# Two-chain code selection for the weight quantiser on the vector engine, with retimed piece handling and a later wait for the adapter products on the tensor engine

A Trainium2 kernel in raw Bass, reviewed for correctness before it was run.

## The reference

~~~python
import numpy as np
import jax
import jax.numpy as jnp
def _softmax(x, axis=-1):
    return jax.nn.softmax(x, axis=axis)
def _gelu(x):
    return jax.nn.gelu(x, approximate=True)
def _silu(x):
    return jax.nn.silu(x)
def _sigmoid(x):
    return jax.nn.sigmoid(x)
def _layernorm(x, axis=-1, eps=1e-05):
    m = jnp.mean(x, axis=axis, keepdims=True)
    v = jnp.var(x, axis=axis, keepdims=True)
    return (x - m) / jnp.sqrt(v + eps)
def _scatter_add(tgt, idx, src, axis=0):
    return tgt.at[idx].add(src)
def _segment_sum(src, seg, n):
    return jax.ops.segment_sum(src, seg, n)
kernel_name = 'mk_cond_resid_d2_seqx_r4_99b236'
def setup_inputs(seed: int=0):
    np.random.seed(seed)
    _w = jnp.asarray
    def _rec_inputs():
        import jax
        import jax.numpy as jnp
        _rk = jax.random.key(seed)
        x = 7.22e-05 + 1 * jax.random.normal(jax.random.fold_in(_rk, 1), (32, 64, 1024), jnp.float32)
        _lenS = 64 - jax.random.randint(jax.random.fold_in(_rk, 7), (32,), 0, max(1, 64 // 4) + 1, jnp.int32)
        _lenS2 = 64 - jax.random.randint(jax.random.fold_in(_rk, 8), (32,), 0, max(1, 64 // 4) + 1, jnp.int32)
        itok_B_2_6 = jax.random.randint(jax.random.fold_in(_rk, 11), (32,), 2, 7, jnp.int32)
        condB_codebook = -0.0625 + 0.715345 * jax.random.normal(jax.random.fold_in(_rk, 12), (32,), jnp.float32)
        return (x, itok_B_2_6, condB_codebook)
    x, itok_B_2_6, condB_codebook = _rec_inputs()
    def _L0_cond_setup():
        import jax, jax.numpy as jnp
        import numpy as np
        B, N, H, F = (4, 128, 1024, 2752)
        L, R, RANK = (1, 16, 16)
        SCALE = 0.5
        key = jax.random.key(seed)
        ks = jax.random.split(key, 12)
        nrm = lambda k, shape, fan: jax.random.normal(k, shape, jnp.float32) * fan ** (-0.5)
        inp = {'x': jax.random.normal(ks[0], (B, N, H), jnp.float32), 'W_gate': nrm(ks[1], (F, H), H), 'W_up': nrm(ks[2], (F, H), H), 'W_down': nrm(ks[3], (H, F), F), 'A_gate': nrm(ks[4], (L, R, RANK, H), H), 'B_gate': nrm(ks[5], (L, R, F, RANK), RANK), 'A_up': nrm(ks[6], (L, R, RANK, H), H), 'B_up': nrm(ks[7], (L, R, F, RANK), RANK), 'A_down': nrm(ks[8], (L, R, RANK, F), F), 'B_down': nrm(ks[9], (L, R, H, RANK), RANK), 'lora_indices': jax.random.randint(ks[10], (B,), 0, R), 'layer_idx': 0}
        return inp
    _L0_cond_all = _L0_cond_setup()
    _L0_cond_in = {k: v for k, v in _L0_cond_all.items() if k in ('W_gate', 'W_up', 'W_down', 'A_gate', 'B_gate', 'A_up', 'B_up', 'A_down', 'B_down')}
    del _L0_cond_all
    def _L1_cond_setup():
        import jax, jax.numpy as jnp
        import numpy as np
        GROUP = 128
        LORA_ALPHA = 32.0
        LORA_RANK = 64
        key = jax.random.key(seed)
        k1, k2, k3, k4 = jax.random.split(key, 4)
        O, I = (1024, 1024)
        x = jax.random.normal(k1, (4, 512, I), dtype=jnp.float32)
        weight = jax.random.normal(k2, (O, I), dtype=jnp.float32) * 0.02
        wg = weight.reshape(O, I // GROUP, GROUP)
        scale_log = jnp.log(jnp.clip(jnp.max(jnp.abs(wg), axis=2, keepdims=True), 1e-05))
        codebook = jnp.array([-1.0, -0.25, 0.0, 1.0], dtype=jnp.float32)
        lora_A = jax.random.normal(k3, (LORA_RANK, I), dtype=jnp.float32) * 0.02
        lora_B = jax.random.normal(k4, (O, LORA_RANK), dtype=jnp.float32) * 0.02
        return {'x': x, 'weight': weight, 'scale_log': scale_log, 'codebook': codebook, 'lora_A': lora_A, 'lora_B': lora_B}
    _L1_cond_all = _L1_cond_setup()
    _L1_cond_in = {k: v for k, v in _L1_cond_all.items() if k in ('weight', 'scale_log', 'lora_A', 'lora_B')}
    del _L1_cond_all
    return {'x': x, 'itok_B_2_6': itok_B_2_6, 'condB_codebook': condB_codebook, 'L0_cond_W_gate': _L0_cond_in['W_gate'], 'L0_cond_W_up': _L0_cond_in['W_up'], 'L0_cond_W_down': _L0_cond_in['W_down'], 'L0_cond_A_gate': _L0_cond_in['A_gate'], 'L0_cond_B_gate': _L0_cond_in['B_gate'], 'L0_cond_A_up': _L0_cond_in['A_up'], 'L0_cond_B_up': _L0_cond_in['B_up'], 'L0_cond_A_down': _L0_cond_in['A_down'], 'L0_cond_B_down': _L0_cond_in['B_down'], 'L1_cond_weight': _L1_cond_in['weight'], 'L1_cond_scale_log': _L1_cond_in['scale_log'], 'L1_cond_lora_A': _L1_cond_in['lora_A'], 'L1_cond_lora_B': _L1_cond_in['lora_B']}
def reference(x, itok_B_2_6, condB_codebook, L0_cond_W_gate, L0_cond_W_up, L0_cond_W_down, L0_cond_A_gate, L0_cond_B_gate, L0_cond_A_up, L0_cond_B_up, L0_cond_A_down, L0_cond_B_down, L1_cond_weight, L1_cond_scale_log, L1_cond_lora_A, L1_cond_lora_B):
    import jax
    import jax.numpy as jnp
    def _L0_cond_ref(x, W_gate, W_up, W_down, A_gate, B_gate, A_up, B_up, A_down, B_down, lora_indices, layer_idx):
        import jax, jax.numpy as jnp
        import numpy as np
        B, N, H, F = (4, 128, 1024, 2752)
        L, R, RANK = (1, 16, 16)
        SCALE = 0.5
        def lora_add(base, inp, A, B):
            Ab = A[layer_idx][lora_indices]
            Bb = B[layer_idx][lora_indices]
            t = jnp.einsum('bri,bni->bnr', Ab, inp)
            return base + jnp.einsum('bor,bnr->bno', Bb, t) * SCALE
        gate = lora_add(jnp.einsum('bnh,fh->bnf', x, W_gate), x, A_gate, B_gate)
        up = lora_add(jnp.einsum('bnh,fh->bnf', x, W_up), x, A_up, B_up)
        act = jax.nn.silu(gate) * up
        down = lora_add(jnp.einsum('bnf,hf->bnh', act, W_down), act, A_down, B_down)
        return down
    def _L1_cond_ref(x, weight, scale_log, codebook, lora_A, lora_B):
        import jax, jax.numpy as jnp
        import numpy as np
        GROUP = 128
        LORA_ALPHA = 32.0
        LORA_RANK = 64
        O, I = weight.shape
        lora_delta = lora_B @ lora_A * (LORA_ALPHA / LORA_RANK)
        cb = codebook / jnp.clip(jnp.max(jnp.abs(codebook)), 1e-08)
        scale = jnp.exp(scale_log)
        wg = (weight + lora_delta).reshape(O, I // GROUP, GROUP)
        normalized = wg / scale
        thresholds = (cb[:-1] + cb[1:]) * 0.5
        idx = jnp.searchsorted(thresholds, normalized, side='left')
        quantized = cb[idx]
        w = jax.lax.stop_gradient(quantized - normalized) + normalized
        w_q = (w * scale).reshape(O, I)
        w_eff = w_q + lora_delta
        return x @ w_eff.T
    x = x + _L0_cond_ref(x, L0_cond_W_gate, L0_cond_W_up, L0_cond_W_down, L0_cond_A_gate, L0_cond_B_gate, L0_cond_A_up, L0_cond_B_up, L0_cond_A_down, L0_cond_B_down, itok_B_2_6, 0)
    x = x + _L1_cond_ref(x, L1_cond_weight, L1_cond_scale_log, condB_codebook, L1_cond_lora_A, L1_cond_lora_B)
    return x
_drawn_inputs = setup_inputs
def setup_inputs(seed=0):
    import zlib
    import numpy as np
    out = dict(_drawn_inputs(seed))
    spreads = {}
    factors = {}
    for name, (base, spread) in spreads.items():
        noise = np.random.default_rng([zlib.crc32(name.encode()), seed]).standard_normal(out[name].shape)
        drawn = base * np.exp(spread * noise) if base else spread * noise
        out[name] = jnp.asarray(drawn.astype(out[name].dtype))
    for name, factor in factors.items():
        out[name] = (out[name] * factor).astype(out[name].dtype)
    return out
~~~

## The kernel before

This version passed the check below.

Parts that the change does not touch are left out, as marked.

~~~python
import concourse.bass as bass
from concourse import mybir
from contextlib import ExitStack
F32 = mybir.dt.float32
F32R = mybir.dt.float32r
I32 = mybir.dt.int32
U8 = mybir.dt.uint8
ALU = mybir.AluOpType
ACT = mybir.ActivationFunctionType
AX = mybir.AxisListType
P = 128
BATCH, SEQ, H = 32, 64, 1024
F = 2752
RANK, NADAPT = 16, 16
LRANK = 64
NCODE = 32
TG = 512
NG = BATCH * SEQ // TG
BG = TG // SEQ
NPAIR = BG // 2
KT = H // P
NT = F // P
FREST = F - NT * P
FT = NT + 1
FC = 3
HT = H // P
UNIT = KT * P
U_A, U_P = 0, 2
U_M = U_P + 2 * NT
U_AD = U_M + 1
U_D = U_AD + FC
U_FFN = U_D + FC * HT
SLOTS = 4
LN_B = FT + HT
PIECES = [(256 * i, 256) for i in range(5)] + [(1280, 384), (1664, 384)]
QCOLS = sum(w for _, w in PIECES)
QW = max(w for _, w in PIECES)
NQ = len(PIECES) * NG
assert QCOLS * NG == KT * H and U_FFN % SLOTS == 0
NPIECE = len(PIECES)
BUFFERS = 2
QSTEPS = 4 + 2 * (NCODE - 1) + 4
HALF = float(0.5)
LOG2E = 1.4426950408889634
LN2_HI, LN2_LO = 0.693359375, -2.12194440e-4
EXP_POLY = [1.9875691500e-4, 1.3981999507e-3, 8.3334519073e-3, 4.1665795894e-2, 1.6666665459e-1,
            5.0000001201e-1]
ROUND = 12582912.0
def build(nc, x_in, idx_in, code_in, w_in, agu_in, bgu_in, ad_in, bd_in, qw_in, slog_in, qa_in, qb_in,
          mask_gu_in, mask_d_in, out):
    ctx = ExitStack()
    with ctx:
        def sb(name, shape, dt=F32):
            return ctx.enter_context(nc.sbuf_tensor(name, shape, dt))
        def sem(name):
            return ctx.enter_context(nc.semaphore(name))
        def dram(name, shape):
            return nc.dram_tensor(name, shape, F32, kind="Internal").ap()
        agu_g = dram("agu_gathered", [NG, 2, P, 2, 4, KT * RANK])
        bgu_g = dram("bgu_gathered", [NG, FT, 2 * RANK, NPAIR, 2 * P])
# ... lines 61 to 70 left out
        w_lo = sb("w_lo", [P, SLOTS, UNIT], F32R)
        w_raw = sb("w_raw", [P, 2, UNIT])
        b_raw = sb("b_raw", [3 * 2 * RANK, NPAIR, 2 * P])
        b_stack = sb("b_stack", [3 * 2 * RANK, NPAIR, 2 * P], F32R)
        t_gu = sb("t_gu", [3 * 2 * RANK, 2, NPAIR, P], F32R)
        t_d = sb("t_d", [3 * 2 * RANK, NPAIR, P], F32R)
        t_masked = sb("t_masked", [P, TG])
        t_rounded = sb("t_rounded", [P, TG], F32R)
        mask_gu = sb("mask_gu", [P, TG // 2])
        mask_d = sb("mask_d", [P, TG])
        gated = sb("gated", [P, 2, TG])
        x1 = sb("x1", [P, 2, TG])
        x_raw = sb("x_raw", [P, 2, TG])
        q_w = sb("q_w", [P, QW])
        q_scale = sb("q_scale", [P, QW])
        q_recip = sb("q_recip", [P, QW])
        q_delta = sb("q_delta", [P, QW])
        q_acc = sb("q_acc", [P, QW])
        q_mask = sb("q_mask", [P, 3, QW], U8)
        q_a = sb("q_a", [LRANK, P])
        q_b = sb("q_b", [LRANK, QW])
        code = sb("code", [P, NCODE])
        small = sb("small", [P, NCODE])
        amax = sb("amax", [P, 1])
        thr = sb("thr", [P, NCODE + 1])
        idx_raw = sb("idx_raw", [1, BATCH], I32)
        idx_f = sb("idx_f", [1, 2, BATCH])
        idx = sb("idx", [1, BATCH], I32)
        def f32(ap):
            return ap.bitcast(F32)
        def bank(name):
            return ctx.enter_context(nc.psum_tensor(name, [P, TG], F32))
        gate_ps = [bank("gate_ps0"), bank("gate_ps1")]
        up_ps = [bank("up_ps0"), bank("up_ps1")]
        t_ps = bank("t_ps")
        out_ps = [bank("out_ps0"), bank("out_ps1")]
        q_ps = bank("q_ps")
        code_ps = q_ps[:, QW:QW + NCODE]
        idx_loaded, code_loaded, masks_loaded = sem("idx_loaded"), sem("code_loaded"), sem("masks_loaded")
        slog_loaded, scale_stored = sem("slog_loaded"), sem("scale_stored")
# ... lines 111 to 119 left out
        t_masked_s, t_rounded_s, t_rest_s = sem("t_masked_s"), sem("t_rounded_s"), sem("t_rest_s")
        t_hi_placed, t_lo_placed = sem("t_hi_placed"), sem("t_lo_placed")
        xsum_done = sem("xsum_done")
        x1_stored, x1_free = sem("x1_stored"), sem("x1_free")
        unit_done, x_used, delta_done = sem("unit_done"), sem("x_used"), sem("delta_done")
        q_step, weff_stored, piece_stored = sem("q_step"), sem("weff_stored"), sem("piece_stored")
        setup_step, idx_ready, code_ready, scale_ready = (sem("setup_step"), sem("idx_ready"),
                                                          sem("code_ready"), sem("scale_ready"))
        def loop(engine, end):
            return nc.Fori(0, end, engines=[engine.engine], hint_back_edge=True)
        block = ctx.enter_context(nc.Block())
        @block.sync
        def _(sp):
            def wait(semaphore, value):
                sp.wait_ge(semaphore, value)
                sp.nop(nofuse=True)
            def load_unit(c, half, src):
                if half is not None:
                    wait(w_split, half * 2 + (c - 1))
                sp.dma_start(w_raw[:, c % 2, :], src).then_inc(w_loaded[c % 2], 16)
            def a_gu(g, s):
                return agu_g[bass.ds(g, 1), s, :, :, :, :].rearrange("a p m b n -> (a p) (m b n)")
            def a_d(g, s):
                return ad_g[bass.ds(g, 1), s, :, :, :].rearrange("a p b n -> (a p) (b n)")
            def w_eff(o):
                return weff_d[:, :, o * P:(o + 1) * P]
            def load_x(m, j, src):
                if not isinstance(m, int) or m >= 2:
                    wait(x_split, m - 1)
                sp.dma_start(x_raw[:, j % 2, :], src[:, j, :]).then_inc(x_loaded[j % 2], 16)
            def load_b(n, src, width):
                wait(b_split, n + 1)
                for c in range(3):
                    sp.dma_start(b_raw[32 * c:32 * c + 32, :, 0:width], src).then_inc(b_loaded, 16)
            def adapter(g, b):
                return bass.ds(sp.value_load(idx[0:1, bass.ds(g * BG + b, 1)], min_val=0, max_val=NADAPT - 1), 1)
# ... lines 156 to 189 left out
            def ffn(g, last):
                half = g * (U_FFN // 2)
                def before(c):
                    if 5 <= c <= 5 + 2 * NT and c % 2 == 1:
                        q = (c - 5) // 2
# ... lines 195 to 245 left out
            def wait_w_eff(o):
                after = sum(at % H >= (o + 1) * P for at, _ in PIECES[-2:])
                wait(weff_stored, 16 * (NQ - after))
            def second(g, last):
                half = NG * (U_FFN // 2) + g * (HT // 2)
# ... lines 251 to 264 left out
            with loop(sp, NG - 1) as g:
                ffn(g, False)
            ffn(NG - 1, True)
            with loop(sp, NG - 1) as g:
                second(g, False)
            second(NG - 1, True)
        @block.gpsimd
        def _(pool):
            def wait(semaphore, value):
                pool.wait_ge(semaphore, value)
                pool.nop(nofuse=True)
            pool.sem_inc(x1_free, BUFFERS)
            pool.sem_inc(piece_stored, 1)
            pool.dma_start(code[:, :], code_in[0:1, :].to_broadcast([P, NCODE])).then_inc(code_loaded, 16)
            pool.dma_start(q_scale[:, 0:KT * H // P], slog_in).then_inc(slog_loaded, 16)
            pool.dma_start(mask_gu[:, :], mask_gu_in).then_inc(masks_loaded, 16)
# ... lines 281 to 287 left out
            def load_piece(g, i):
                at, width = PIECES[i]
                pos = bass.ds(g * QCOLS + at, width)
                pool.dma_start(q_a[:, :], qa_in[:, bass.ds(g * 8 + at // 256, 1), :].rearrange("r a n -> r (a n)")).then_inc(q_loaded, 16)
                pool.dma_start(q_b[:, 0:width], qb_in[:, at:at + width]).then_inc(q_loaded, 16)
                pool.dma_start(q_w[:, 0:width], qw_in[:, pos]).then_inc(q_loaded, 16)
                for r, buffer in ((1, q_recip), (0, q_scale)):
                    pool.dma_start(buffer[:, 0:width], scale_row[r:r + 1, pos].to_broadcast([P, width])).then_inc(q_loaded, 16)
            def store_x1(n, j, dst):
                wait(evac_done, n + 1 + BUFFERS)
                pool.dma_start(dst, x1[:, j % 2, :]).then_inc(x1_stored, 16)
                wait(x1_stored, n * 16 + 16)
                pool.sem_inc(x1_free, 1)
            def piece(g, last, i):
                n, (at, width) = g * NPIECE + i, PIECES[i]
                wait(q_step, n * QSTEPS + (QSTEPS + 1))
                if i + 1 < NPIECE:
                    load_piece(g, i + 1)
                elif not last:
                    load_piece(g + 1, 0)
                pool.dma_start(weff_flat[:, bass.ds(g * QCOLS + at, width)], q_acc[:, 0:width]).then_inc(weff_stored, 16)
                wait(weff_stored, n * 16 + 16)
                pool.sem_inc(piece_stored, 1)
            def ffn(g, last):
                for i in range(5):
                    piece(g, last, i)
                for j in range(HT):
                    store_x1(g * HT + j, j, x1_d[bass.ds(g, 1), :, j, :].rearrange("a p n -> (a p) n"))
                    if j % 4 == 2:
                        piece(g, last, 5 + j // 4)
            def second(g):
                for o in range(HT):
                    store_x1(NG * HT + g * HT + o, o, out[bass.ds(g, 1), o, :, :].rearrange("a p n -> (a p) n"))
            load_piece(0, 0)
            with loop(pool, NG - 1) as g:
                ffn(g, False)
            ffn(NG - 1, True)
            with loop(pool, NG) as g:
                second(g)
            wait(x1_stored, 16 * 2 * NG * HT)
        @block.scalar
        def _(act):
            def copy(dst, src):
                return nc.scalar.activation(dst, src, ACT.Copy)
            def round_unit(c, half):
                act.wait_ge(w_loaded[c % 2], 16 * (half + (c // 2 + 1)))
                copy(w_hi[:, c % SLOTS, :], w_raw[:, c % 2, :]).then_inc(w_rounded, 1)
            def round_x(m, j, half, evac):
                act.wait_ge(x_loaded[j % 2], 16 * (half + (j // 2 + 1)))
                if evac:
                    act.wait_ge(evac_done, m - KT + 1 + BUFFERS)
                return copy(x_hi[:, j:j + 1, :] if isinstance(j, int) else x_hi[:, j, :], x_raw[:, j % 2:j % 2 + 1, :])
            def round_b(n, width):
                act.wait_ge(b_loaded, n * 48 + 48)
                copy(b_stack[:, :, 0:width], b_raw[:, :, 0:width]).then_inc(b_rounded, 1)
            def place_t(n, half_rows, dst):
                act.wait_ge(t_masked_s, n + 1)
# ... lines 345 to 347 left out
                for c, m, p in parts:
                    rows = slice(32 * (2 * m + p), 32 * (2 * m + p) + 32)
                    last = copy(dst(slice(32 * c, 32 * c + 32), m, p), f32(t_source(rows, half_rows, m, p)))
                last.then_inc(t_hi_placed, 1)
            def t_source(rows, both_sets, m, p):
                if both_sets:
                    return t_rounded[rows, :].rearrange("r (s p n) -> r s p n", s=2, p=2)[:, :, p, :]
                return t_rounded[rows, (2 * m + p) * P:(2 * m + p + 1) * P]
            def gu_dst(rows, m, p):
                return t_gu[rows, m, :, :].rearrange("r (s p) n -> r s p n", s=2)[:, :, p, :]
            def d_dst(rows, m, p):
                return t_d[rows, 2 * m + p, :]
            def silu_pair(q, k):
                act.wait_ge(act_split, q + 1)
# ... lines 362 to 422 left out
            def second(g, last):
                base, half = NG * U_FFN + g * HT, NG * (U_FFN // 2) + g * (HT // 2)
                m = (NG + 1) * KT + g * KT
                for v in range(HT):
                    if v == HT - 1 and not last:
                        for k in range(KT - 1):
                            act.wait_ge(x_used, g * (KT - 1) + (k + 1))
                            round_x(m + k, k, (NG + 1) * 4 + g * 4, True).then_inc(x_rounded, 1)
                    act.wait_ge(unit_done, base + (v + 1))
                    if v == HT - 1 and not last:
                        round_x(m + v, v, (NG + 1) * 4 + g * 4, True).then_inc(x_rounded, 1)
                    if v < HT - SLOTS or not last:
                        round_unit(SLOTS + v, half)
# ... lines 436 to 441 left out
        def _(dve):
# ... lines 443 to 460 left out
            def split_unit(c, u):
                dve.wait_ge(w_rounded, u + 1)
                nc.vector.tensor_tensor(w_lo[:, c % SLOTS, :], w_raw[:, c % 2, :], f32(w_hi[:, c % SLOTS, :]),
                                        ALU.subtract).then_inc(w_split, 1)
            def split_x(m, j, at):
                dve.wait_ge(x_rounded, m + 1)
                nc.vector.tensor_tensor(x_lo[:, at, :], x_raw[:, j % 2:j % 2 + 1, :], f32(x_hi[:, at, :]),
                                        ALU.subtract).then_inc(x_split, 1)
            def split_b(n, width):
                rows = slice(2 * RANK, 4 * RANK)
                dve.wait_ge(b_rounded, n + 1)
                nc.vector.tensor_tensor(b_stack[rows, :, 0:width], b_raw[rows, :, 0:width],
                                        f32(b_stack[rows, :, 0:width]), ALU.subtract).then_inc(b_split, 1)
            for j in range(2):
                split_x(j, j, slice(j, j + 1))
# ... lines 476 to 501 left out
            for make in chain:
                n += 1
                step(n, make())
            nc.vector.tensor_copy(code_ps, code[:, :]).then_inc(code_ready, 1)
            dve.wait_ge(slog_loaded, 16)
            w = KT * H // P
            sx, sn, sr, sp_ = q_scale[:, 0:w], q_scale[:, w:2 * w], q_scale[:, 2 * w:3 * w], q_scale[:, 3 * w:4 * w]
            s1, s2 = q_w[:, 0:w], q_w[:, w:2 * w]
            STT = nc.vector.scalar_tensor_tensor
            chain = [
                lambda: nc.vector.tensor_scalar(sx, sx, -110.0, 92.0, ALU.max, ALU.min),
                lambda: nc.vector.tensor_scalar(sn, sx, LOG2E, None, ALU.mult),
                lambda: nc.vector.tensor_scalar(sn, sn, ROUND, ROUND, ALU.add, ALU.subtract),
                lambda: STT(sr, sn, -LN2_HI, sx, ALU.mult, ALU.add),
                lambda: STT(sr, sn, -LN2_LO, sr, ALU.mult, ALU.add),
                lambda: nc.vector.tensor_scalar(sp_, sr, EXP_POLY[0], EXP_POLY[1], ALU.mult, ALU.add),
            ]
            for coef in EXP_POLY[2:]:
                chain.append(lambda: nc.vector.tensor_tensor(sp_, sp_, sr, ALU.mult))
                chain.append(lambda c=coef: nc.vector.tensor_scalar(sp_, sp_, c, None, ALU.add))
            chain += [
                lambda: nc.vector.tensor_tensor(sp_, sp_, sr, ALU.mult),
                lambda: nc.vector.tensor_tensor(sp_, sp_, sr, ALU.mult),
                lambda: nc.vector.tensor_tensor(sp_, sp_, sr, ALU.add),
                lambda: nc.vector.tensor_scalar(sp_, sp_, 1.0, None, ALU.add),
                lambda: nc.vector.tensor_scalar(s1, sn, 0.5, None, ALU.mult),
                lambda: nc.vector.tensor_scalar(s1, s1, ROUND, ROUND, ALU.add, ALU.subtract),
                lambda: nc.vector.tensor_tensor(s2, sn, s1, ALU.subtract),
                lambda: nc.vector.tensor_scalar(s1.bitcast(I32), s1, 127.0, 8388608.0, ALU.add, ALU.mult),
                lambda: nc.vector.tensor_scalar(s2.bitcast(I32), s2, 127.0, 8388608.0, ALU.add, ALU.mult),
                lambda: nc.vector.tensor_tensor(sp_, sp_, s1, ALU.mult),
            ]
            for make in chain:
                n += 1
                step(n, make())
            step(n + 1, nc.vector.tensor_tensor(sx, sp_, s2, ALU.mult))
            nc.vector.reciprocal(q_recip[:, 0:w], sx).then_inc(scale_ready, 1)
            def piece_steps(n, width):
                delta, w, acc = q_delta[:, 0:width], q_w[:, 0:width], q_acc[:, 0:width]
                steps = []
                def add(make, after=None, before=None):
                    at = len(steps)
                    need = at if after is None else after
                    def run():
                        if before:
                            before()
                        if need > 0:
                            dve.wait_ge(q_step, n * QSTEPS + (need + 1))
                        make().then_inc(q_step, 1)
                    steps.append(run)
                def inputs():
                    dve.wait_ge(q_loaded, n * 80 + 80)
                    dve.wait_ge(delta_done, n + 1)
                add(lambda: nc.vector.tensor_scalar(delta, q_ps[:, 0:width], HALF, None, ALU.mult), before=inputs)
                add(lambda: nc.vector.tensor_tensor(w, w, delta, ALU.add))
                add(lambda: nc.vector.tensor_tensor(w, w, q_recip[:, 0:width], ALU.mult))
                add(lambda: nc.vector.tensor_copy(acc, code[:, 0:1].to_broadcast([P, width])), after=0,
                    before=lambda: dve.wait_ge(piece_stored, n + 1))
                def above(i):
                    add(lambda: nc.vector.tensor_scalar(q_mask[:, i % 3, 0:width], w, thr[:, i + 1:i + 2], None,
                                                        ALU.is_gt))
                def last_mask(at):
                    dve.wait_ge(q_step, n * QSTEPS + (at + 1))
                    dve.nop(nofuse=True)
                def take(i):
                    at = len(steps)
                    add(lambda: nc.vector.copy_predicated(acc, q_mask[:, i % 3, 0:width],
                                                          code_ps[:, i + 1:i + 2].to_broadcast([P, width])),
                        after=0, before=(lambda: last_mask(at)) if i == NCODE - 2 else None)
                above(0)
                for i in range(NCODE - 1):
                    if i + 1 < NCODE - 1:
                        above(i + 1)
                    take(i)
                add(lambda: nc.vector.tensor_tensor(acc, acc, w, ALU.subtract))
                add(lambda: nc.vector.tensor_tensor(acc, acc, w, ALU.add))
                add(lambda: nc.vector.tensor_tensor(acc, acc, q_scale[:, 0:width], ALU.mult))
                add(lambda: nc.vector.tensor_tensor(acc, acc, delta, ALU.add))
                assert len(steps) == QSTEPS
                return steps
            def share(steps, k, of):
                for run in steps[QSTEPS * k // of:QSTEPS * (k + 1) // of]:
                    run()
            def place_t(n, mask, src, dst, pairs):
                nc.vector.tensor_tensor(t_masked[:, :].rearrange("p (a n) -> p a n", a=pairs),
                                        t_ps[:, :].rearrange("p (a n) -> p a n", a=pairs), mask,
                                        ALU.mult).then_inc(t_masked_s, 1)
                dve.wait_ge(t_rounded_s, n + 1)
                nc.vector.tensor_tensor(t_masked[:, :], t_masked[:, :], f32(t_rounded[:, :]),
                                        ALU.subtract).then_inc(t_rest_s, 1)
                dve.wait_ge(t_rest_s, n + 1)
                for m in range(2):
                    for p in range(2):
                        rows = slice(32 * (2 * m + p), 32 * (2 * m + p) + 32)
                        last = nc.vector.tensor_copy(dst(m, p), src(rows, m, p))
                last.then_inc(t_lo_placed, 1)
            LO = slice(4 * RANK, 6 * RANK)
            def place_gu(g):
                place_t(2 * g, mask_gu[:, :].rearrange("p (a n) -> p a n", a=1).to_broadcast([P, 2, TG // 2]),
                        lambda rows, m, p: t_masked[rows, :].rearrange("r (s p n) -> r s p n", s=2, p=2)[:, :, p, :],
                        lambda m, p: t_gu[LO, m, :, :].rearrange("r (s p) n -> r s p n", s=2)[:, :, p, :], 2)
# ... lines 603 to 606 left out
            def product(q, k):
                dve.wait_ge(silu_done, q + 1)
                nc.vector.tensor_tensor(gated[:, k % 2, :], gated[:, k % 2, :], up_ps[k % 2][:, :],
                                        ALU.mult).then_inc(prod_done, 1)
            def split_act(q, k, at):
                dve.wait_ge(act_rounded, q + 1)
                nc.vector.tensor_tensor(act_lo[:, at, :], gated[:, k % 2:k % 2 + 1, :], f32(act_hi[:, at, :]),
                                        ALU.subtract).then_inc(act_split, 1)
            def residual(n, j, at):
                dve.wait_ge(x1_free, n + 1)
                nc.vector.tensor_tensor(x1[:, j % 2:j % 2 + 1, :], f32(x_hi[:, at, :]), f32(x_lo[:, at, :]),
                                        ALU.add).then_inc(xsum_done, 1)
            def evacuate(n, j):
                dve.wait_ge(xsum_done, n + 1)
                nc.vector.tensor_tensor(x1[:, j % 2, :], x1[:, j % 2, :], out_ps[j % 2][:, :],
                                        ALU.add).then_inc(evac_done, 1)
            dve.wait_ge(masks_loaded, 32)
            def ffn(g):
# ... lines 625 to 629 left out
                done(1)
                split_b(g * LN_B, 2 * P)
                place_gu(g)
                split_unit(5, base + 5)
                with loop(dve, 5) as i:
                    steps = piece_steps(g * NPIECE + i, 256)
                    for k in range(8):
                        dve.wait_ge(unit_done, base + i * 8 + (3 + k))
                        if k % 2 == 1:
                            q = i * 4 + k // 2
                            product(g * FT + q, k // 2)
                            split_b(g * LN_B + q + 1, 2 * P)
                            split_act(g * FT + q, k // 2, bass.ds(q, 1))
                        split_unit(6 + k, base + i * 8 + (6 + k))
                        if k >= 2:
                            share(steps, k - 2, 6)
                done(42)
                split_unit(46, base + 46)
                done(43)
                product(g * FT + 20, 0)
                split_b(g * LN_B + 21, 2 * P)
                split_act(g * FT + 20, 0, slice(20, 21))
                split_unit(47, base + 47)
# ... lines 653 to 661 left out
                    done(v)
                    split_unit(v + 4, base + v + 4)
                done(47)
                place_d(g)
                split_unit(51, base + 51)
                with loop(dve, 2) as it:
                    steps = piece_steps(g * NPIECE + it + 5, PIECES[5][1])
                    for k in range(12):
                        j = it * 4 + k // 3
                        if k % 3 == 2:
                            residual(g * HT + j, k // 3, bass.ds(j, 1))
                        dve.wait_ge(unit_done, base + it * 12 + (U_D + 1 + k))
                        if k % 3 == 0:
                            split_b(g * LN_B + FT + j, P)
                        if k % 3 == 2:
                            evacuate(g * HT + j, k // 3)
                            split_x((g + 1) * KT + j, k // 3, bass.ds(j, 1))
                        split_unit(52 + k, base + it * 12 + (52 + k))
                        if k >= 2:
                            share(steps, k - 2, 10)
            def second(g, last):
                base = NG * U_FFN + g * HT
                m = (NG + 1) * KT + g * KT
                for v in range(HT):
                    n = NG * HT + g * HT + v
                    if v == HT - 1 and not last:
                        for k in range(KT - 1):
                            split_x(m + k, k, slice(k, k + 1))
                    residual(n, v, slice(v, v + 1))
                    dve.wait_ge(unit_done, base + (v + 1))
                    evacuate(n, v)
                    if v == HT - 1 and not last:
                        split_x(m + v, v, slice(v, v + 1))
                    if v < HT - SLOTS or not last:
                        split_unit(SLOTS + v, base + SLOTS + v)
            with loop(dve, NG) as g:
                ffn(g)
            with loop(dve, NG - 1) as g:
                second(g, False)
            second(NG - 1, True)
        @block.tensor
        def _(pe):
            mm = nc.tensor.matmul
            def three(out_ap, w_hi_ap, w_lo_ap, m_hi, m_lo, start, stop=False):
                mm(out_ap, w_hi_ap, m_hi, start=start, stop=False)
                mm(out_ap, w_hi_ap, m_lo, start=False, stop=False)
                return mm(out_ap, w_lo_ap, m_hi, start=False, stop=stop)
            def unit(slot, out_ap, moving, start=True, stop=False, tiles=KT, wait=None, mark=None):
                for k in range(tiles):
                    if wait:
                        wait(k)
                    m_hi, m_lo = moving(k)
                    n = m_hi.shape[0]
                    cols = slice(k * P, (k + 1) * P)
                    last = three(out_ap, w_hi[0:n, slot, cols], w_lo[0:n, slot, cols], m_hi, m_lo,
                                 start and k == 0, stop and k == tiles - 1)
                    if mark:
                        mark(k, last)
                return last
            def x_moving(k):
                return x_hi[:, k, :], x_lo[:, k, :]
            def lora(out_tile, b_ap, t_ap, stop=True):
                for pair in range(NPAIR):
                    last = mm(out_tile[:, pair * P:(pair + 1) * P], b_ap[:, pair, :], t_ap[:, pair, :],
                              start=False, stop=stop and pair == NPAIR - 1)
                return last
            def delta(n, width):
                pe.wait_ge(q_loaded, n * 80 + 80)
                mm(q_ps[:, 0:width], q_a[:, :], q_b[:, 0:width], start=True, stop=True).then_inc(delta_done, 1)
            def pair(base, c, q, k, n_b):
                pe.wait_ge(w_split, base + c + 1)
                pe.wait_ge(prod_done, q + 1)
                unit(c % SLOTS, gate_ps[k % 2][:, :], x_moving)
                pe.wait_ge(b_split, n_b + 2)
                lora(gate_ps[k % 2], b_stack[:, :, 0:P], t_gu[:, 0, :, :]).then_inc(unit_done, 1)
            def pair_up(base, c, k):
                pe.wait_ge(w_split, base + c + 1)
                unit(c % SLOTS, up_ps[k % 2][:, :], x_moving)
                lora(up_ps[k % 2], b_stack[:, :, P:2 * P], t_gu[:, 1, :, :]).then_inc(unit_done, 1)
            def ffn(g):
                base = g * U_FFN
                for s in range(2):
                    pe.wait_ge(w_split, base + s + 1)
                    cols = slice(s * TG // 2, (s + 1) * TG // 2)
                    for k in range(KT):
                        if s == 0:
                            pe.wait_ge(x_split, g * KT + (k + 1))
                        last = three(t_ps[:, cols], w_hi[:, s, k::KT], w_lo[:, s, k::KT], x_hi[:, k, cols],
                                     x_lo[:, k, cols], k == 0, k == KT - 1)
                    last.then_inc(unit_done, 1)
                with loop(pe, 5) as i:
                    for k in range(8):
                        if k == 3:
                            delta(g * NPIECE + i, 256)
                        if k == 0:
                            pe.wait_ge(t_hi_placed, 2 * g + 1)
                            pe.wait_ge(t_lo_placed, 2 * g + 1)
                        if k % 2 == 0:
                            pair(base + i * 8, 2 + k, g * FT + i * 4 + k // 2, k // 2, g * LN_B + i * 4 + k // 2)
                        else:
                            pair_up(base + i * 8, 2 + k, k // 2)
                pair(base, 42, g * FT + 20, 0, g * LN_B + 20)
                pair_up(base, 43, 0)
                pe.wait_ge(w_split, base + U_M + 1)
                pe.wait_ge(prod_done, g * FT + NT + 1)
                unit(U_M % SLOTS, gate_ps[1][:, :], x_moving)
                pe.wait_ge(b_split, g * LN_B + FT + 1)
                lora(gate_ps[1], b_stack[:, :, 0:P], t_gu[:, 0, :, :], stop=False)
                lora(gate_ps[1], b_stack[:, :, P:2 * P], t_gu[:, 1, :, :]).then_inc(unit_done, 1)
                def act_moving(t):
                    rows = FREST if t == NT else P
                    return act_hi[0:rows, t, :], act_lo[0:rows, t, :]
                for s in range(FC):
                    c = U_AD + s
                    pe.wait_ge(w_split, base + c + 1)
                    for k in range(min(KT, FT - s * KT)):
                        t = s * KT + k
                        m_hi, m_lo = act_moving(t)
                        n = m_hi.shape[0]
                        pe.wait_ge(act_split, g * FT + (t + 1 + BUFFERS))
                        last = three(t_ps[:, :], w_hi[0:n, c % SLOTS, k::KT], w_lo[0:n, c % SLOTS, k::KT], m_hi, m_lo,
                                     t == 0, t == FT - 1)
                    last.then_inc(unit_done, 1)
                with loop(pe, 2) as it:
                    for k in range(12):
                        c = U_D + k
                        jj = k // 3
                        s = k % 3
                        n = g * HT + it * 4 + jj
                        pe.wait_ge(w_split, base + it * 12 + (c + 1))
                        if s == 0:
                            pe.wait_ge(evac_done, n + 1)
                        last = unit(c % SLOTS, out_ps[jj % 2][:, :], lambda k: act_moving(s * KT + k), start=s == 0,
                                    tiles=min(KT, FT - s * KT))
                        if s == 2:
                            if k == 2:
                                pe.wait_ge(t_hi_placed, 2 * g + 2)
                                pe.wait_ge(t_lo_placed, 2 * g + 2)
                            pe.wait_ge(b_split, g * LN_B + it * 4 + (FT + jj + 2))
                            last = lora(out_ps[jj % 2], b_stack[:, :, 0:P], t_d[:, :, :])
                        last.then_inc(unit_done, 1)
                        if k == 2:
                            delta(g * NPIECE + it + 5, PIECES[5][1])
            def second(g):
                base = NG * U_FFN + g * HT
                for o in range(HT):
                    pe.wait_ge(w_split, base + o + 1)
                    pe.wait_ge(evac_done, g * HT + (NG * HT + o + 1))
                    def wait(k):
                        pe.wait_ge(x_split, NG * KT + g * KT + (k + 1))
                    def mark(k, last):
                        if k < KT - 1:
                            last.then_inc(x_used, 1)
                    unit(o % SLOTS, out_ps[o % 2][:, :], x_moving, stop=True, wait=wait if o == 0 else None,
                         mark=mark if o == HT - 1 else None).then_inc(unit_done, 1)
            with loop(pe, NG) as g:
                ffn(g)
            with loop(pe, NG) as g:
                second(g)
def kernel(**inputs):
# ... lines 822 to 824 left out
    def tiles(w, n_k, n_m):
        return w.reshape(n_m, -1, n_k, P).transpose(0, 3, 2, 1)
    def padded(a, axis, size):
        shape = list(a.shape)
        shape[axis] = size - shape[axis]
        return np.concatenate([a, np.zeros(shape, a.dtype)], axis)
    x = np.asarray(inputs["x"])
    w_gate, w_up, w_down = (np.asarray(inputs[f"L0_cond_W_{n}"]) for n in ("gate", "up", "down"))
# ... lines 833 to 835 left out
    FP = FC * KT * P
# ... lines 837 to 851 left out
    qb = np.concatenate([lora_b.T, lora_b.T], 1)
    rows, cols = np.arange(P)[:, None], np.arange(TG)[None, :]
    arrays = {
        "x_in": x.reshape(NG, TG, KT, P).transpose(0, 3, 2, 1),
        "idx_in": np.asarray(inputs["itok_B_2_6"]).reshape(1, BATCH),
        "code_in": np.asarray(inputs["condB_codebook"]).reshape(1, NCODE),
        "w_in": units,
        "agu_in": agu.reshape(NADAPT, P, 2, RANK * KT),
# ... lines 860 to 871 left out
    aps = {n: nc.dram_tensor(n, a.shape, mybir.dt.from_np(a.dtype), kind="ExternalInput").ap()
           for n, a in arrays.items()}
    out = nc.dram_tensor("out", [NG, HT, P, TG], F32, kind="ExternalOutput").ap()
# ... lines 875 to 878 left out
~~~

## The change

The 31 sequential threshold and select pairs of each weight piece become two independent chains of 15, one from code 0 and one from code 16. A final compare against the middle threshold merges them, so the vector engine has other work to issue while a dependent select drains. The pool engine handles the two late pieces after the fourth store of each half, and the delta product and step shares for those pieces start one unit later. The tensor engine runs the first gate unit's main matmuls before it waits for the placed adapter products.

~~~diff
--- before.py
+++ after.py
@@ -38,9 +38,10 @@
 NQ = len(PIECES) * NG
 assert QCOLS * NG == KT * H and U_FFN % SLOTS == 0
 NPIECE = len(PIECES)
 BUFFERS = 2
-QSTEPS = 4 + 2 * (NCODE - 1) + 4
+MID = NCODE // 2
+QSTEPS = 5 + 2 * (NCODE - 1) + 4
 HALF = float(0.5)
 LOG2E = 1.4426950408889634
 LN2_HI, LN2_LO = 0.693359375, -2.12194440e-4
 EXP_POLY = [1.9875691500e-4, 1.3981999507e-3, 8.3334519073e-3, 4.1665795894e-2, 1.6666665459e-1,
@@ -85,9 +86,10 @@
         q_scale = sb("q_scale", [P, QW])
         q_recip = sb("q_recip", [P, QW])
         q_delta = sb("q_delta", [P, QW])
         q_acc = sb("q_acc", [P, QW])
-        q_mask = sb("q_mask", [P, 3, QW], U8)
+        q_acc2 = sb("q_acc2", [P, QW])
+        q_mask = sb("q_mask", [P, 4, QW], U8)
         q_a = sb("q_a", [LRANK, P])
         q_b = sb("q_b", [LRANK, QW])
         code = sb("code", [P, NCODE])
         small = sb("small", [P, NCODE])
@@ -312,9 +314,9 @@
                 for i in range(5):
                     piece(g, last, i)
                 for j in range(HT):
                     store_x1(g * HT + j, j, x1_d[bass.ds(g, 1), :, j, :].rearrange("a p n -> (a p) n"))
-                    if j % 4 == 2:
+                    if j % 4 == 3:
                         piece(g, last, 5 + j // 4)
             def second(g):
                 for o in range(HT):
                     store_x1(NG * HT + g * HT + o, o, out[bass.ds(g, 1), o, :, :].rearrange("a p n -> (a p) n"))
@@ -554,26 +556,42 @@
                     dve.wait_ge(delta_done, n + 1)
                 add(lambda: nc.vector.tensor_scalar(delta, q_ps[:, 0:width], HALF, None, ALU.mult), before=inputs)
                 add(lambda: nc.vector.tensor_tensor(w, w, delta, ALU.add))
                 add(lambda: nc.vector.tensor_tensor(w, w, q_recip[:, 0:width], ALU.mult))
+                add(lambda: nc.vector.tensor_copy(q_acc2[:, 0:width], code[:, MID:MID + 1].to_broadcast([P, width])),
+                    after=0)
                 add(lambda: nc.vector.tensor_copy(acc, code[:, 0:1].to_broadcast([P, width])), after=0,
                     before=lambda: dve.wait_ge(piece_stored, n + 1))
-                def above(i):
-                    add(lambda: nc.vector.tensor_scalar(q_mask[:, i % 3, 0:width], w, thr[:, i + 1:i + 2], None,
-                                                        ALU.is_gt))
-                def last_mask(at):
-                    dve.wait_ge(q_step, n * QSTEPS + (at + 1))
-                    dve.nop(nofuse=True)
-                def take(i):
+                chains = ((acc, 0), (q_acc2[:, 0:width], MID))
+                def above(chain, i, after):
+                    first = chains[chain][1]
+                    add(lambda: nc.vector.tensor_scalar(q_mask[:, 2 * (i % 2) + chain, 0:width], w,
+                                                        thr[:, first + i + 1:first + i + 2], None, ALU.is_gt), after=after)
+                def take(chain, i, before=None):
+                    target, first = chains[chain]
+                    code_of = code_ps[:, first + i + 1:first + i + 2]
+                    add(lambda: nc.vector.copy_predicated(target, q_mask[:, 2 * (i % 2) + chain, 0:width],
+                                                          code_of.to_broadcast([P, width])), after=0, before=before)
+                def settle():
                     at = len(steps)
-                    add(lambda: nc.vector.copy_predicated(acc, q_mask[:, i % 3, 0:width],
-                                                          code_ps[:, i + 1:i + 2].to_broadcast([P, width])),
-                        after=0, before=(lambda: last_mask(at)) if i == NCODE - 2 else None)
-                above(0)
-                for i in range(NCODE - 1):
-                    if i + 1 < NCODE - 1:
-                        above(i + 1)
-                    take(i)
+                    def run():
+                        dve.wait_ge(q_step, n * QSTEPS + (at + 1))
+                        dve.nop(nofuse=True)
+                    return run
+                above(0, 0, len(steps))
+                above(1, 0, 0)
+                for i in range(MID - 1):
+                    if i + 1 < MID - 1:
+                        above(0, i + 1, 0)
+                        above(1, i + 1, len(steps) - 1)
+                        take(0, i)
+                    else:
+                        take(0, i, settle())
+                    take(1, i)
+                add(lambda: nc.vector.tensor_scalar(q_mask[:, 2 * ((MID - 1) % 2), 0:width], w,
+                                                    thr[:, MID:MID + 1], None, ALU.is_gt))
+                add(lambda: nc.vector.copy_predicated(acc, q_mask[:, 2 * ((MID - 1) % 2), 0:width],
+                                                      q_acc2[:, 0:width]), after=0, before=settle())
                 add(lambda: nc.vector.tensor_tensor(acc, acc, w, ALU.subtract))
                 add(lambda: nc.vector.tensor_tensor(acc, acc, w, ALU.add))
                 add(lambda: nc.vector.tensor_tensor(acc, acc, q_scale[:, 0:width], ALU.mult))
                 add(lambda: nc.vector.tensor_tensor(acc, acc, delta, ALU.add))
@@ -676,10 +694,10 @@
                         if k % 3 == 2:
                             evacuate(g * HT + j, k // 3)
                             split_x((g + 1) * KT + j, k // 3, bass.ds(j, 1))
                         split_unit(52 + k, base + it * 12 + (52 + k))
-                        if k >= 2:
-                            share(steps, k - 2, 10)
+                        if k >= 3:
+                            share(steps, k - 3, 9)
             def second(g, last):
                 base = NG * U_FFN + g * HT
                 m = (NG + 1) * KT + g * KT
                 for v in range(HT):
@@ -727,13 +745,16 @@
                 return last
             def delta(n, width):
                 pe.wait_ge(q_loaded, n * 80 + 80)
                 mm(q_ps[:, 0:width], q_a[:, :], q_b[:, 0:width], start=True, stop=True).then_inc(delta_done, 1)
-            def pair(base, c, q, k, n_b):
+            def pair(base, c, q, k, n_b, first=None):
                 pe.wait_ge(w_split, base + c + 1)
                 pe.wait_ge(prod_done, q + 1)
                 unit(c % SLOTS, gate_ps[k % 2][:, :], x_moving)
                 pe.wait_ge(b_split, n_b + 2)
+                if first is not None:
+                    pe.wait_ge(t_hi_placed, 2 * first + 1)
+                    pe.wait_ge(t_lo_placed, 2 * first + 1)
                 lora(gate_ps[k % 2], b_stack[:, :, 0:P], t_gu[:, 0, :, :]).then_inc(unit_done, 1)
             def pair_up(base, c, k):
                 pe.wait_ge(w_split, base + c + 1)
                 unit(c % SLOTS, up_ps[k % 2][:, :], x_moving)
@@ -752,13 +773,11 @@
                 with loop(pe, 5) as i:
                     for k in range(8):
                         if k == 3:
                             delta(g * NPIECE + i, 256)
-                        if k == 0:
-                            pe.wait_ge(t_hi_placed, 2 * g + 1)
-                            pe.wait_ge(t_lo_placed, 2 * g + 1)
                         if k % 2 == 0:
-                            pair(base + i * 8, 2 + k, g * FT + i * 4 + k // 2, k // 2, g * LN_B + i * 4 + k // 2)
+                            pair(base + i * 8, 2 + k, g * FT + i * 4 + k // 2, k // 2, g * LN_B + i * 4 + k // 2,
+                                 g if k == 0 else None)
                         else:
                             pair_up(base + i * 8, 2 + k, k // 2)
                 pair(base, 42, g * FT + 20, 0, g * LN_B + 20)
                 pair_up(base, 43, 0)
@@ -799,9 +818,9 @@
                                 pe.wait_ge(t_lo_placed, 2 * g + 2)
                             pe.wait_ge(b_split, g * LN_B + it * 4 + (FT + jj + 2))
                             last = lora(out_ps[jj % 2], b_stack[:, :, 0:P], t_d[:, :, :])
                         last.then_inc(unit_done, 1)
-                        if k == 2:
+                        if k == 3:
                             delta(g * NPIECE + it + 5, PIECES[5][1])
             def second(g):
                 base = NG * U_FFN + g * HT
                 for o in range(HT):
~~~

## The check

The check is the build for the chip, then a run in the instruction-level simulator with its race detector on. The run must end, and the outputs must be finite and agree with the reference within bounds. The ways it can end:

A. it passes
B. a data race: two accesses to the same memory (SBUF, PSUM or DRAM) that nothing orders, a PSUM bank conflict among them
C. a semaphore race: a wait that different increments can meet, or an increment or clear that is not ordered with a wait and can change what the wait sees
D. deadlock or hang: instructions wait on each other for ever, whether the build finds the cycle, the simulator stops, or the run times out
E. NaN or inf turns up in an output or on the way
F. wrong values: finite, but they differ from the reference by more than the check allows
G. a read of memory that was never written or still holds another tile's data, or an access out of bounds
H. the build refuses the kernel: no space, an operand or instruction that the hardware rules do not allow, or a check of the builder such as low-precision accumulation
I. the chip stops the program with an error

## The review, before the run

**Step count.** Five opening steps, 30 `above`, 30 `take`, one middle compare, one merge and four closing steps give 71. `QSTEPS = 5 + 2 * (NCODE - 1) + 4` is 71, and the assert checks it. Shares of 6 and of 9 both cover all 71 steps, and the pool's wait for `n * QSTEPS + (QSTEPS + 1)` scales with them.

**RAW inside the chains.** Let iteration i begin at step B = 7 + 4i. `above(0, i+1)` is B with no wait. `above(1, i+1)` is B+1 with `after=len(steps) - 1`, which is B, so steps 0 to B-1 are complete. `take(0, i)` and `take(1, i)` are B+2 and B+3. Their masks come from steps B-4 and B-3, and the previous writes of `acc` and `q_acc2` are B-2 and B-1. All are covered. At i = 14 `settle()` waits for everything. The middle compare uses the default full wait, and the merge uses `settle()` again.

**WAR on `q_mask`, the least trusted place.** `above(0, i+1)` writes slot `2 * ((i+1) % 2)`, last read by `take(0, i-1)` at B-2. The latest wait before B, on `above(1, i)`, covers only steps below B-4. For i = 1, step 11 writes slot 0, step 9 reads it, and the last wait covered steps 0 to 6. No semaphore orders this pair; only the vector engine's program order does. Chain 1 is safe because its own wait covers the read.

The earlier instruction streams its reads before a later one on the same in-order pipe can write. The Trainium skill's VectorE page measures stale data for a same-engine read after write, not for this direction. A detector that wants a semaphore for every same-engine conflict would stop here. The old code had no such unsynchronised pair in the visible part, so it gives no precedent.

**Values.** Chain 0 uses `thr[1..15]` and codes 1 to 15. Chain 1 uses `thr[17..31]` and codes 17 to 31, seeded with code 16. The merge uses `thr[16]`. The codebook is unsorted, but the reference search over 31 thresholds has its root at that same threshold. If the hidden `thr` setup reproduces the search, as the passing version implies, the split gives the same index. Selection is by copy, so values stay exact.

**`q_acc2`.** It is written over the full width before use. The next piece rewrites it only after `q_loaded`, which the pool issues after all earlier `q_step` increments.

**PSUM bank `q_ps`.** `delta` writes the bank that holds `code_ps`. It waits for `q_loaded` of piece n, which follows the last select of piece n-1. Selects of piece n follow `delta_done`. Moving `delta` to k == 3 keeps both orders.

**Deadlock, late pieces.** The vector engine reaches step 0 at k = 3 after `unit_done` of that unit, and PE's next action is `delta`. Piece 6 is loaded by the pool in piece 5, after `store_x1` of j = 3. That needs only work from it = 0. Residual j = 6 needs five stores, so it needs piece 5 finished, and piece 5 depends on nothing in it = 1. In the last group, weight column o = 2 needs 27 stored pieces at k = 10 of it = 1; piece 5 is stored without needing that unit. Column o = 5 needs piece 6, which follows store j = 7, and all its inputs are already issued.

**Tensor wait.** `unit` for c = 2 writes only `gate_ps[0]`, guarded by `prod_done`. `t_gu` is first read in `lora`, after both moved waits. No increment lies between the old and new positions, so no new cycle appears.

**Space.** Visible tensors, plus the likely hidden `w_hi`, `x_hi`, `x_lo`, `act_hi` and `act_lo`, come to about 209,500 bytes per partition. The change adds 1,920, reaching about 211,400. The Trainium skill's SBUF page leaves roughly 208 KiB, or 212,992. It is tight but fits.

**Operands.** The merge is an fp32 `copy_predicated` with a U8 mask, all starting at partition 0. Indices stop at 31.

The mask reuse remains the one open doubt. In-order issue on one engine is the reason to expect it to hold.

A 0.61, B 0.25, C 0.02, D 0.03, E 0.01, F 0.03, G 0.01, H 0.03, I 0.01

Forecast: A

## The result

The version failed with a data race.

~~~text
RaceCondition: Single-core race (core 0)
WRITE(q_mask) without proper synchronization with prior op READ(q_mask) which is DVE instruction #97, but this WRITE is only synchronized with DVE instructions through #91.
Prior Instruction I-3901 : DVE CopyPredicated out=[dt.float32@q_acc_set:[[384, 128], [1, 256]]] in=[dt.uint8@q_mask_set+768:[[1536, 128], [1, 256]], dt.float32@q_ps_set+386:[[512, 128], [0, 256]]]  update:S[q_step]++1
Current Instruction I-3903 : DVE TensorScalarPtr out=[dt.uint8@q_mask_set+768:[[1536, 128], [1, 256]]] in=[dt.float32@q_w_set:[[384, 128], [1, 256]], dt.float32@thr_set+4:[[33, 128], [1, 1]]] op0=AluOpType.is_gt reverse0=False op1=AluOpType.bypass reverse1=False apply_transpose=False is_tensor_scalar_addr=False is_scalar_tensor_tensor=False is_tensor_tensor_scan=False negate_second_output=False  update:S[q_step]++1
~~~

## The repair

A later version passed the same check. Against the failing version:

~~~diff
--- before.py
+++ after.py
@@ -82,19 +82,19 @@
         gated = sb("gated", [P, 2, TG])
         x1 = sb("x1", [P, 2, TG])
         x_raw = sb("x_raw", [P, 2, TG])
         q_w = sb("q_w", [P, QW])
         q_scale = sb("q_scale", [P, QW])
         q_recip = sb("q_recip", [P, QW])
         q_delta = sb("q_delta", [P, QW])
         q_acc = sb("q_acc", [P, QW])
         q_acc2 = sb("q_acc2", [P, QW])
-        q_mask = sb("q_mask", [P, 4, QW], U8)
+        q_mask = sb("q_mask", [P, 6, QW], U8)
         q_a = sb("q_a", [LRANK, P])
         q_b = sb("q_b", [LRANK, QW])
         code = sb("code", [P, NCODE])
         small = sb("small", [P, NCODE])
         amax = sb("amax", [P, 1])
         thr = sb("thr", [P, NCODE + 1])
         idx_raw = sb("idx_raw", [1, BATCH], I32)
         idx_f = sb("idx_f", [1, 2, BATCH])
         idx = sb("idx", [1, BATCH], I32)
@@ -558,44 +558,44 @@
                 add(lambda: nc.vector.tensor_tensor(w, w, delta, ALU.add))
                 add(lambda: nc.vector.tensor_tensor(w, w, q_recip[:, 0:width], ALU.mult))
                 add(lambda: nc.vector.tensor_copy(q_acc2[:, 0:width], code[:, MID:MID + 1].to_broadcast([P, width])),
                     after=0)
                 add(lambda: nc.vector.tensor_copy(acc, code[:, 0:1].to_broadcast([P, width])), after=0,
                     before=lambda: dve.wait_ge(piece_stored, n + 1))
                 chains = ((acc, 0), (q_acc2[:, 0:width], MID))
                 def above(chain, i, after):
                     first = chains[chain][1]
-                    add(lambda: nc.vector.tensor_scalar(q_mask[:, 2 * (i % 2) + chain, 0:width], w,
+                    add(lambda: nc.vector.tensor_scalar(q_mask[:, 2 * (i % 3) + chain, 0:width], w,
                                                         thr[:, first + i + 1:first + i + 2], None, ALU.is_gt), after=after)
                 def take(chain, i, before=None):
                     target, first = chains[chain]
                     code_of = code_ps[:, first + i + 1:first + i + 2]
-                    add(lambda: nc.vector.copy_predicated(target, q_mask[:, 2 * (i % 2) + chain, 0:width],
+                    add(lambda: nc.vector.copy_predicated(target, q_mask[:, 2 * (i % 3) + chain, 0:width],
                                                           code_of.to_broadcast([P, width])), after=0, before=before)
                 def settle():
                     at = len(steps)
                     def run():
                         dve.wait_ge(q_step, n * QSTEPS + (at + 1))
                         dve.nop(nofuse=True)
                     return run
                 above(0, 0, len(steps))
                 above(1, 0, 0)
                 for i in range(MID - 1):
                     if i + 1 < MID - 1:
                         above(0, i + 1, 0)
                         above(1, i + 1, len(steps) - 1)
                         take(0, i)
                     else:
                         take(0, i, settle())
                     take(1, i)
-                add(lambda: nc.vector.tensor_scalar(q_mask[:, 2 * ((MID - 1) % 2), 0:width], w,
+                add(lambda: nc.vector.tensor_scalar(q_mask[:, 2 * ((MID - 1) % 3), 0:width], w,
                                                     thr[:, MID:MID + 1], None, ALU.is_gt))
-                add(lambda: nc.vector.copy_predicated(acc, q_mask[:, 2 * ((MID - 1) % 2), 0:width],
+                add(lambda: nc.vector.copy_predicated(acc, q_mask[:, 2 * ((MID - 1) % 3), 0:width],
                                                       q_acc2[:, 0:width]), after=0, before=settle())
                 add(lambda: nc.vector.tensor_tensor(acc, acc, w, ALU.subtract))
                 add(lambda: nc.vector.tensor_tensor(acc, acc, w, ALU.add))
                 add(lambda: nc.vector.tensor_tensor(acc, acc, q_scale[:, 0:width], ALU.mult))
                 add(lambda: nc.vector.tensor_tensor(acc, acc, delta, ALU.add))
                 assert len(steps) == QSTEPS
                 return steps
             def share(steps, k, of):
                 for run in steps[QSTEPS * k // of:QSTEPS * (k + 1) // of]:
~~~

## Which parts matter

Each of these was run through the same check:

- the repair without its part at lines 590 to 592 (from `add(lambda: nc.vector.tensor_scalar(q_mask[:, 2 * ((MID - 1) % 2), 0:w`) of the failing version: passed the check
- only the part of the repair at lines 567 to 567 (from `add(lambda: nc.vector.tensor_scalar(q_mask[:, 2 * (i % 2) + chain, 0:w`) of the failing version: was refused by the build ("IndexError: index 4 for dimension 1 is out of range [0, 4) for [128, 4, 384]. Note bass does not support negative indexing. /   line 663, in ffn: share(steps, k - 2, 6) /   line 602, in share: run()")
- only the part of the repair at lines 572 to 572 (from `add(lambda: nc.vector.copy_predicated(target, q_mask[:, 2 * (i % 2) + `) of the failing version: was refused by the build ("IndexError: index 4 for dimension 1 is out of range [0, 4) for [128, 4, 384]. Note bass does not support negative indexing. /   line 663, in ffn: share(steps, k - 2, 6) /   line 602, in share: run()")
- the repair without its part at lines 91 to 91 (from `q_mask = sb("q_mask", [P, 4, QW], U8)`) of the failing version: was refused by the build ("IndexError: index 4 for dimension 1 is out of range [0, 4) for [128, 4, 384]. Note bass does not support negative indexing. /   line 663, in ffn: share(steps, k - 2, 6) /   line 602, in share: run()")
- the repair without its part at lines 572 to 572 (from `add(lambda: nc.vector.copy_predicated(target, q_mask[:, 2 * (i % 2) + `) of the failing version: failed with a data race ("RaceCondition: Single-core race (core 0) / READ(q_mask) without proper synchronization with prior op WRITE(q_mask) which is DVE instruction #99, but this READ is only synchronized with DVE instructions through #98. / Prior Instruction I-3903 : DVE TensorScalarPtr out=[dt.uint8@q_mask_set:[[2304, 128], [1, 256]]] in=[dt.float32@q_w_set:[[384, 128], [1, 256]], dt.float32@thr_set+4:[[33, 128], [1, 1]]] op0=AluOpType.is_gt reverse0=False op1=AluOpType.bypass reverse1=False apply_transpose=False is_tensor_scalar_addr=False is_scalar_tensor_tensor=False is_ten")
- only the part of the repair at lines 91 to 91 (from `q_mask = sb("q_mask", [P, 4, QW], U8)`) of the failing version: failed with a data race, as before

## Why

The fault is the reuse distance of chain 0's mask slots. `above` writes `q_mask[:, 2 * (i % 2) + chain, 0:width]`, so each chain alternates between two slots. Chain 0's later compares are issued by `above(0, i + 1, 0)`. Because `need` is 0 there, `run` skips its wait on `q_step`. Of the compares inside the loop, only chain 1's, `above(1, i + 1, len(steps) - 1)`, carries one.

The operands identify the pair. The prior read takes code element `q_ps_set+386`, which is `QW` + 2, so it is `take(0, 1)`. Its mask at +768 is slot 2 of 384 bytes each. The current write uses `thr_set+4`, so it is `above(0, 3)`, and 2 * (3 % 2) is slot 2 again.

Steps 0 to 6 are the opening five and the two first compares. Each loop iteration but the last, which adds two, adds four:
- step 11 is `above(0, 2)`
- step 12 is `above(1, 2)`
- step 13 is `take(0, 1)`, DVE #97
- step 14 is `take(1, 1)`
- step 15 is `above(0, 3)`, the reported write

The last `q_step` wait before step 15 is on step 12. Its need is 11, so it proves steps 0 to 10 complete. It cannot cover step 13.

The figure #91 fits the interleaving. `share(steps, k - 2, 6)` cuts 71 steps at 11 and 23. Between steps 10 and 11 stand four vector operations, apart from waits: `product`, `split_b`, `split_act` and `split_unit`. If waits are not numbered, counting back from #97 makes step 11 #95, `product` #91 and step 10 #90. The extra one past step 10 is probably proved by `split_act`'s wait on `act_rounded`, which should follow `prod_done`. The scalar code for that is left out, so this link is an inference.

It would also explain why step 11 writing slot 0 after step 9's read was not reported first. That pair straddles the share boundary, while steps 13 and 15 lie inside one share.

The repair gives each chain three slots. With B the step of `above(0, i + 1)`, the slot was then last read at B-6. The wait on `above(1, i)`, at B-3, proves all steps through B-5, so the old read is covered. No wait is added; the existing waits become sufficient. That is a real ordering cure. Chain 1 needed nothing: its compare at B+1 waits through B-1, where its slot was last read.

Three parts belong together: the declaration at line 91, the index in `above` at line 567 and the index in `take` at line 572. The declaration alone still races. Either index alone, or the repair without the declaration, is refused with `index 4 for dimension 1 is out of range [0, 4)`. The repair without line 572 races the other way: step 17, `take(0, 2)`, still reads slot 0, which step 15 now writes as #99, while the wait at step 16 reaches only #98. That also confirms steps 14 and 15 as #98 and #99.

Lines 590 to 592 are not needed. The middle compare has the default full wait and the merge has `settle()`, so any one slot serves both; the repair without them passed. The repair without line 567 alone was not run.

The retimed pool and tensor code, `q_acc2` and the split into two chains stand unchanged in the passing version, so none of them fails the check by itself.

## On a chip

Nothing shown settles this. The Trainium skill's VectorE page measures stale data for a same-engine read after write with no semaphore, and says one intervening operation removed it; it reports nothing for a write after a read. Here one instruction (step 14) lies between the read and the write, so harm looks unlikely, but what the runs prove is only that the checker objects.

## The review in hindsight

The review found the fault: it put the `q_mask` write-after-read in chain 0 as the least trusted place, stated that no semaphore orders B against B-2, and cleared chain 1 correctly. It then forecast A, with 0.25 on B.

The step that went wrong is "In-order issue on one engine is the reason to expect it to hold." It assumed, without support, that the detector accepts program order on one engine.

The sentence "The old code had no such unsynchronised pair in the visible part, so it gives no precedent" should have pointed the other way. The old `above` took the default full wait, so every mask overwrite was ordered through `q_step`, a semaphore the same engine increments. The old `last_mask` added a wait for the one select left uncovered, and `place_t` waits on its own `t_rest_s`. A passing version with a same-engine wait at each of these places gives no sign that program order alone is accepted.

The worked example was also not the pair that failed. It took steps 9 and 11 without placing the cut of `share(steps, k - 2, 6)` at step 11, where `split_act`'s wait probably orders them. Between steps 13 and 15 stands only step 14, which carries no wait.

## What to carry to other kernels

When waits between instructions of one engine are thinned out, check overwrites as well as reads: for each write to a rotating slot, find the slot's last reader and the last wait before the write, and compare the step numbers. Here the check rejected a write after a read on the vector engine when only program order separated them. If the reuse distance is too short, one more slot can let the existing waits cover it, provided that the allocation, the writer's index and the reader's index change together.
